# A change to a kernel

A Trainium2 kernel in raw Bass. Each change is traced through the code before it is run; then its result is given, and at the end why.

## The inputs

From the reference program:

~~~python
kernel_name = 'mk_macaron_d1_jaxref_r4_b3d023'
~~~

The reference program's inputs, by name, type and shape:

~~~text
L0_attn_x: float32 [2, 4096, 256]
L0_attn_Wk: float32 [256, 256]
L0_attn_bk: float32 [256]
L0_attn_Wv: float32 [256, 256]
L0_attn_bv: float32 [256]
L0_attn_ln_g: float32 [256]
L0_attn_ln_b: float32 [256]
L0_attn_Wo: float32 [256, 256]
L0_attn_bo: float32 [256]
L0_ffn_W_r: float32 [256, 256]
L0_ffn_W_k: float32 [256, 256]
L0_ffn_W_v: float32 [256, 256]
L0_ffn_mu_r: float32 [256]
L0_ffn_mu_k: float32 [256]
~~~

## The kernel

This version passes the check below. Parts that the changes do not touch are left out, as marked.

~~~python
from contextlib import ExitStack
import concourse.bass as bass
from concourse import mybir
F32 = mybir.dt.float32
F32R = mybir.dt.float32r
BF16 = mybir.dt.bfloat16
I32 = mybir.dt.int32
ALU = mybir.AluOpType
ACT = mybir.ActivationFunctionType
P = 128
LN_EPS = 1e-5
NORM_EPS = 1e-12
STAT = 6
def need(engine, semaphore, count):
    if isinstance(count, int) and count <= 0:
        return
    engine.wait_ge(semaphore, count)
def rounds(engine, n, peel, body):
    def has(first, left):
        return lambda b, d: (b + d >= 0 or not first) and b + d < 2 * (left + 1)
    body(0, has(True, peel))
    with engine.Fori(1, n - peel) as j:
        body(j, has(False, peel))
    for left in reversed(range(peel)):
        body(n - 1 - left, has(False, left))
def at(j, b, d):
    return j + (b + d) // 2, (b + d) % 2
def macaron(nc, x, w_kv, w_o, w_r, w_k, w_v, b_kv, b_o, columns, out):
    B, L, D = x.shape
    FC = D // P
    NT = L // P
    Q = D // 4
    CT = 4
    DT = 2
    CW = CT * P
    NJ = NT // CT
    NP = NT // 2
    NS = B * NJ
    MS = B * NP
    assert B == 2 and D == 2 * P and L % CW == 0
    with ExitStack() as ctx:
        def sb(name, shape, dt=F32):
            return ctx.enter_context(nc.sbuf_tensor(name, shape, dt))
        def sem(name):
            return ctx.enter_context(nc.semaphore(name))
        res = sb("res", [P, B * NT * D])
        wkv = sb("wkv", [P, FC, 2 * D])
        wo = sb("wo", [P, FC, D])
        wffn = sb("wffn", [P, 3, FC, D])
        wffn_hi = sb("wffn_hi", [P, 3, FC, D], F32R)
        wffn_lo = sb("wffn_lo", [P, 3, FC, D], F32R)
        cols = sb("cols", [P, 4 * FC])
        mur, muk, lng, lnb = (cols[:, i * FC:(i + 1) * FC] for i in range(4))
        lnb_rows = sb("lnb_rows", [P, FC, P])
        bias = sb("bias", [P, 3 * D])
        bias_rest = sb("bias_rest", [P, 3 * D])
        bias_mid = sb("bias_mid", [P, 3 * D], BF16)
        bias_part = sb("bias_part", [P, 3 * D], BF16)
        bias3 = sb("bias3", [P, 3 * D], BF16)
        ones = sb("ones", [P, P], BF16)
        ident = sb("ident", [P, P])
        upto = sb("upto", [P, P])
        after = sb("after", [P, P])
        zeros = sb("zeros", [P, D])
# ... lines 65 to 108 left out
        ret = sb("ret", [P, 2, 2, D])
        normed = sb("normed", [P, 2, D])
        normedT = sb("normedT", [P, FC, 2 * P])
        bank = [ctx.enter_context(nc.psum_tensor(f"bank{i}", [P, 2, 512], F32)) for i in range(4)]
        k_ps, v_ps = bank[1][:, :, :], bank[3][:, :, :]
        transpose_banks, receptance_banks = ([bank[i][:, :, :], bank[2 - i][:, :, :]] for i in (0, 2))
        v_tok = v_ps.rearrange("p h (t n) -> p (h t) n", n=D)
        t_bank = bank[0][:, 0, :].rearrange("p (f t) -> p f t", f=FC)
        o_bank = bank[0][:, 1, :].rearrange("p (t n) -> p t n", t=2)
        keys = [bank[1][:, b, :].rearrange("p (t n) -> p t n", t=2) for b in range(2)]
        values = [bank[2][:, b, :].rearrange("p (t n) -> p t n", t=2) for b in range(2)]
        memory = [bank[3][:, b, 0:D] for b in range(2)]
        def tiles(tile, n):
            return res[:, bass.ds(tile * D, n * D)].rearrange("p (t n) -> p t n", n=D)
        def rows(dram, b, j, n):
            return dram[b, bass.ds(j * (n * P), n * P), :].rearrange("(t p) n -> p t n", p=P)
        consts_in = sem("consts_in")
        late_consts_in = sem("late_consts_in")
        consts_pool = sem("consts_pool")
        setup = sem("setup")
        lnb_folded = sem("lnb_folded")
        weights_ready = sem("weights_ready")
        mem_ready = sem("mem_ready")
        shift_zeroed = sem("shift_zeroed")
        table_loaded = sem("table_loaded")
        x_in = [sem(f"x_in{b}") for b in range(2)]
        x_out = [sem(f"x_out{b}") for b in range(2)]
        FFN_SEMS = ["st_done", "stats_done", "var_done", "rstd_done", "shift_done", "xn_done", "xn_act_done", "T_done", "carry_done", "xnT_done",
                    "diff_done", "xk_done", "xkhi_done", "xklo_done", "xr_done", "xrhi_done", "xrlo_done", "k_done",
# ... lines 138 to 140 left out
        MEM_SEMS = ["st_done", "mv_done", "var_done", "std_done", "rstd_done", "scales_done", "xn_done", "T_done", "xnT_done",
# ... lines 142 to 149 left out
        def capped(count):
            return min(count, MS) if isinstance(count, int) else count
        def x_ready(engine, stage, b, j):
            if stage == 0:
                engine.wait_ge(x_in[b], 16 * (j + 1))
# ... lines 155 to 200 left out
        def ret_total(engine, j, b, i):
# ... lines 202 to 204 left out
            additions(engine, [(ret[:, b, i, :], rhalf[:, i, 0, :, :].rearrange("p c n -> p (c n)"),
                                rhalf[:, i, 1, :, :].rearrange("p c n -> p (c n)"), ALU.add)], ret_done[i])
        @block.sync
        def _(sp):
            def load_x(b, j):
                sp.dma_start(tiles(b * NT + j * CT, CT), rows(x, b, j, CT)).then_inc(x_in[b], 16)
            load_x(0, 0)
            for i, w in enumerate((w_k, w_r, w_v)):
                sp.dma_start(wffn[:, i, :, :], w.rearrange("(f p) n -> p f n", p=P)).then_inc(consts_in, 16)
            sp.dma_start(cols[:, :], columns).then_inc(consts_in, 16)
            load_x(1, 0)
            for dst, src in ((wkv[:, :, :], w_kv.rearrange("(f p) n -> p f n", p=P)),
                             (wo[:, :, :], w_o.rearrange("(f p) n -> p f n", p=P)),
                             (bias[:, 0:2 * D], b_kv.partition_broadcast(P)),
                             (bias[:, 2 * D:], b_o.partition_broadcast(P))):
                sp.dma_start(dst, src).then_inc(late_consts_in, 16)
            with sp.Fori(1, NJ) as j:
                for b in range(2):
                    sp.wait_ge(x_in[b], 16 * j)
                    load_x(b, j)
            done = ffn_sems[1]["res_done"]
            with sp.Fori(0, NJ) as j:
                for b in range(2):
                    sp.wait_ge(done, 2 * j + b + 1)
                    sp.dma_start(rows(out, b, j, CT), tiles(b * NT + j * CT, CT)).then_inc(x_out[b], 16)
            for b in range(2):
                sp.wait_ge(x_out[b], 16 * NJ)
        @block.vector
        def _(dve):
            own_steps = 0
            def own(instruction):
                nonlocal own_steps
                own_steps += 1
                instruction.then_inc(setup, 1)
                dve.wait_ge(setup, own_steps)
            def prepare_ffn():
                dve.wait_ge(consts_in, 16 * 4)
                own(nc.vector.tensor_scalar(wffn[:, 2, :, :], wffn[:, 2, :, :], 0.5, None, ALU.mult))
                own(nc.vector.tensor_copy(wffn_hi[:, :, :, :], wffn[:, :, :, :]))
                nc.vector.tensor_tensor(wffn_lo[:, :, :, :], wffn[:, :, :, :], wffn_hi[:, :, :, :].bitcast(F32),
                                        ALU.subtract).then_inc(weights_ready, 1)
            def prepare_memory():
                dve.wait_ge(late_consts_in, 16 * 4)
                own(nc.vector.tensor_copy(lnb_rows[:, :, :], lnb.unsqueeze(2).to_broadcast([P, FC, P])))
                own(nc.vector.memset(bias3[:, :], 0.0))
                nc.vector.memset(ones[:, :], 1.0).then_inc(lnb_folded, 1)
                dve.wait_ge(lnb_folded, 2)
                own(nc.vector.tensor_tensor(bias[:, 2 * D:], v_tok[:, 0, :], bias[:, 2 * D:], ALU.add))
                for f in range(FC):
                    nc.vector.tensor_scalar(wo[:, f, :], wo[:, f, :], lng[:, f:f + 1], None, ALU.mult)
                own(nc.vector.tensor_copy(bias_part[:, :], bias[:, :]))
                nc.vector.tensor_copy(bias3[0:1, :], bias_part[0:1, :])
                own(nc.vector.tensor_tensor(bias_rest[:, :], bias[:, :], bias_part[:, :], ALU.subtract))
                own(nc.vector.tensor_copy(bias_mid[:, :], bias_rest[:, :]))
                nc.vector.tensor_copy(bias3[32:33, :], bias_mid[32:33, :])
                own(nc.vector.tensor_tensor(bias_rest[:, :], bias_rest[:, :], bias_mid[:, :], ALU.subtract))
                own(nc.vector.tensor_copy(bias3[64:65, :], bias_rest[64:65, :]))
                nc.vector.tensor_scalar(eps4[:, :, 0:2], pos[:, :].rearrange("p (j i) -> p j i", i=2), LN_EPS, None, ALU.mult)
                nc.vector.memset(eps4[:, :, 2:4], LN_EPS).then_inc(mem_ready, 1)
            def ffn(stage):
                e = ffn_sems[stage]
                xT_ps = transpose_banks[stage]
                r_tok = receptance_banks[stage].rearrange("p h (t n) -> p (h t) n", n=D)
                def stats(j, b):
                    x_ready(dve, stage, b, j)
                    t = tiles(b * NT + j * CT, CT)
                    for i in range(CT):
                        last = nc.vector.bn_stats(st[:, b, i, :], t[:, i, :])
                    last.then_inc(e["st_done"], 1)
                def aggregate(j, b):
                    for i in range(CT):
                        last = nc.vector.bn_aggr(mv[:, b, i, :], st[:, b, i, :])
                    last.then_inc(e["stats_done"], 1)
                def normalize(j, b):
                    s = 2 * j + b
                    dve.wait_ge(e["rstd_done"], s + 1)
                    need(dve, e["T_done"], s - 1)
                    nc.vector.scalar_tensor_tensor(shift[:, b, DT:], mv[:, b, DT:, 0], -1.0, rstd[:, b, DT:],
                                                   ALU.mult, ALU.mult).then_inc(e["shift_done"], 1)
                    t = tiles(b * NT + j * CT, CT)
                    for i in range(DT):
                        last = nc.vector.tensor_scalar(xn[:, b, i, :], t[:, i, :], mv[:, b, i, 0:1], rstd[:, b, i:i + 1],
                                                       ALU.subtract, ALU.mult)
                    last.then_inc(e["xn_done"], 1)
                def difference(j, b):
                    s = 2 * j + b
                    dve.wait_ge(e["xnT_done"], s + 1)
                    need(dve, e["xr_done"], FC * s)
                    nc.vector.tensor_tensor(diff[:, :, :], xnT[:, b, :, 1:CW + 1], xnT[:, b, :, 0:CW],
                                            ALU.subtract).then_inc(e["diff_done"], 1)
                def mix(j, b, f, dst, mu, read, done):
                    s = 2 * j + b
                    dve.wait_ge(e["diff_done"], s + 1)
                    for semaphore in read:
                        need(dve, e[semaphore], s)
                    nc.vector.scalar_tensor_tensor(dst[:, f, :], diff[:, f, :], mu[:, f:f + 1], xnT[:, b, f, 0:CW],
                                                   ALU.mult, ALU.add).then_inc(e[done], 1)
                def square_low(j, b, o):
                    s = 2 * j + b
                    dve.wait_ge(e["kacthi_done"], 2 * s + o + 1)
                    nc.vector.tensor_tensor(kact_lo[:, o, :], kact[:, o, :], kact_hi[:, o, :].bitcast(F32),
                                            ALU.subtract).then_inc(e["kactlo_done"], 1)
                def gating(j, b):
                    s = 2 * j + b
                    dve.wait_ge(e["gate_done"], s + 1)
                    dve.wait_ge(e["v_done"], s + 1)
                    need(dve, e["res_done"], s)
                    nc.vector.tensor_tensor(gated, v_tok, gate, ALU.mult).then_inc(e["gated_done"], 1)
                def mix_key(j, b, f):
                    mix(j, b, f, xk, muk, ["xkhi_done", "xklo_done"], "xk_done")
                def mix_receptance(j, b, f):
                    mix(j, b, f, xr, mur, ["xrhi_done", "xrlo_done"], "xr_done")
                def own_wait(s):
                    dve.wait_ge(e["st_done"], s + 1)
                    nc.vector.memset(spare[:, :], 0.0)
                def stats_of(j, b):
                    stats(j, b)
                    own_wait(2 * j + b)
                    aggregate(j, b)
                def first_stats():
                    stats_of(0, 0)
                    stats_of(0, 1)
                def first_mix(meanwhile):
                    normalize(0, 0)
                    normalize(0, 1)
                    difference(0, 0)
                    mix_key(0, 0, 0)
                    mix_key(0, 0, 1)
                    meanwhile()
                    mix_receptance(0, 0, 0)
                    mix_receptance(0, 0, 1)
                    stats_of(1, 0)
                    stats_of(1, 1)
                def body(j, has):
                    for b in range(2):
                        nj, nb = at(j, b, 1)
                        mixing = has(b, 1)
                        if has(b, 2):
                            normalize(j + 1, b)
                        if has(b, -1):
                            gating(*at(j, b, -1))
                        if mixing:
                            difference(nj, nb)
                            mix_key(nj, nb, 0)
                            mix_key(nj, nb, 1)
                        square_low(j, b, 0)
                        square_low(j, b, 1)
                        if mixing:
                            mix_receptance(nj, nb, 0)
                            mix_receptance(nj, nb, 1)
                        if has(b, 4):
                            stats_of(j + 2, b)
                def steps():
                    rounds(dve, NJ, 2, body)
                def last_gating():
                    gating(NJ - 1, 1)
                return first_stats, first_mix, steps, last_gating
            def mem():
                def ln_stats(r, ret_at, res_at):
                    q = (ret_at or res_at)[1]
                    need(dve, m["res_done"], capped(r - 1))
                    need(dve, m["normed_done"], r - 5)
                    if ret_at is not None:
# ... lines 368 to 384 left out
                def ln_variance(r, ret_at, res_at):
# ... lines 386 to 388 left out
                    nc.vector.tensor_tensor(n_var[:, q, lo:hi], n_mv[:, q, lo:hi, 1],
                                            eps4[:, bass.ds(pj, 1), lo:hi].rearrange("p j i -> p (j i)"), ALU.add).then_inc(m["var_done"], 1)
                def ln_inverse(r, ret_at, res_at):
                    q, lo, hi = ln_span(ret_at, res_at)
# ... lines 393 to 412 left out
                def key_unit(j, b):
# ... lines 414 to 417 left out
                    nc.vector.tensor_tensor(khat[:, b, :, :].rearrange("p t (c n) -> p t c n", n=Q),
                                            keys[b].rearrange("p t (c n) -> p t c n", n=Q),
                                            kinv[:, :, :].unsqueeze(2).to_broadcast([P, 2, 4, Q]), ALU.mult).then_inc(m["khat_done"], 1)
                def all_products(dst, b, i, of, done):
                    nc.vector.tensor_tensor(
                        dst[:, i, :, :].rearrange("p (a b) n -> p a b n", a=4),
# ... lines 424 to 437 left out
                def residual(j, b):
                    s = 2 * j + b
                    dve.wait_ge(m["O_done"], s + 1)
                    dve.wait_ge(m["res_done"], s + 1)
                    t = tiles(b * NT + j * 2, 2)
                    nc.vector.tensor_tensor(t, o_bank, t, ALU.add).then_inc(m["x_done"], 1)
                def first_layernorms():
                    dve.wait_ge(ffn_sems[0]["res_done"], B)
# ... lines 446 to 459 left out
                def body(j, has):
                    for b in range(2):
                        s = 2 * j + b
                        if has(b, 1):
                            key_unit(*at(j, b, 1))
                            bind(*at(j, b, 1), 0)
                        retrieve(j, b, 0)
                        where = at(j, b, -1) if has(b, -1) else None, at(j, b, 3) if has(b, 3) else None
                        ln_stats(s + 3, *where)
                        dve.wait_ge(m["st_done"], s + 4)
                        if has(b, 1):
                            bind(*at(j, b, 1), 1)
                        ln_moments(s + 3, *where)
                        ret_halves(nc.vector, j, b, 0)
                        ln_variance(s + 3, *where)
                        ret_total(nc.vector, j, b, 0)
                        ln_inverse(s + 3, *where)
                        retrieve(j, b, 1)
                        ln_scales(s + 3, *where)
                        if has(b, 2):
                            key_max(j + 1, b)
                        if has(b, -2):
                            residual(j - 1, b)
                        if has(b, 2):
                            key_inverse(j + 1, b)
                def steps():
                    rounds(dve, NP, 2, body)
                def last_layernorm():
                    where = (NP - 1, 1), None
                    ln_stats(MS + 3, *where)
                    dve.wait_ge(m["st_done"], MS + 4)
                    residual(NP - 1, 0)
                    ln_all(MS + 3, *where)
                def last_residual():
                    residual(NP - 1, 1)
                return first_layernorms, first_bind, steps, last_layernorm, last_residual
            first_stats, first_mix, ffn_steps, last_gating = ffn(0)
            first_layernorms, first_bind, mem_steps, last_layernorm, last_residual = mem()
            first_stats()
            prepare_ffn()
            first_mix(lambda: None)
            prepare_memory()
            ffn_steps()
            first_layernorms()
            last_gating()
            first_bind()
            mem_steps()
            first_stats, first_mix, ffn_steps, last_gating = ffn(1)
            first_stats()
            last_layernorm()
            first_mix(last_residual)
            ffn_steps()
            last_gating()
        @block.scalar
        def _(act):
            tables = 0
            def load_table(function):
                nonlocal tables
                need(act, table_loaded, tables)
                nc.scalar.activation(spare_act[:, :], eps_tile[:, 0:1], function).then_inc(table_loaded, 1)
                tables += 1
            def ffn(stage):
                e = ffn_sems[stage]
                xT_ps = transpose_banks[stage]
                r_tok = receptance_banks[stage].rearrange("p h (t n) -> p (h t) n", n=D)
                def evict_xT(j, b, first):
                    s = 2 * j + b
                    act.wait_ge(e["T_done"], s + 1)
                    need(act, e["xr_done"], FC * (s - 1))
                    if not first:
                        nc.scalar.copy(xnT[:, b, :, 0:1], xnT[:, b, :, CW:CW + 1]).then_inc(e["carry_done"], 1)
                        act.wait_ge(e["carry_done"], s - 1)
                    nc.scalar.copy(xnT[:, b, :, 1:CW + 1], xT_ps).then_inc(e["xnT_done"], 1)
                def normalize(j, b):
                    s = 2 * j + b
                    act.wait_ge(e["shift_done"], s + 1)
                    t = tiles(b * NT + j * CT, CT)
                    for i in range(DT, CT):
                        last = nc.scalar.activation(xn[:, b, i, :], t[:, i, :], ACT.Identity, bias=shift[:, b, i:i + 1],
                                                    scale=rstd[:, b, i:i + 1])
                    last.then_inc(e["xn_act_done"], 1)
                def key_high(j, b):
                    s = 2 * j + b
                    act.wait_ge(e["xk_done"], FC * (s + 1))
                    need(act, e["k_done"], 2 * s)
                    nc.scalar.copy(xk_hi[:, :, :], xk[:, :, :]).then_inc(e["xkhi_done"], 1)
                def receptance_high(j, b):
                    s = 2 * j + b
                    act.wait_ge(e["xr_done"], FC * (s + 1))
                    need(act, e["r_done"], s)
                    nc.scalar.copy(xr_hi[:, :, :], xr[:, :, :]).then_inc(e["xrhi_done"], 1)
                def relu(j, b, o):
                    s = 2 * j + b
# ... lines 553 to 558 left out
                def square_high(j, b, o):
                    s = 2 * j + b
                    act.wait_ge(e["kact_done"], 2 * s + o + 1)
                    need(act, e["v_done"], s)
                    nc.scalar.copy(kact_hi[:, o, :], kact[:, o, :]).then_inc(e["kacthi_done"], 1)
                def key_activation(j, b):
                    relu(j, b, 0)
# ... lines 566 to 570 left out
                def sigmoid(j, b):
                    s = 2 * j + b
                    act.wait_ge(e["r_done"], s + 1)
                    need(act, e["gated_done"], s)
                    nc.scalar.activation(gate, r_tok, ACT.Sigmoid).then_inc(e["gate_done"], 1)
                def first_block():
                    evict_xT(0, 0, True)
                    normalize(0, 1)
                    evict_xT(0, 1, True)
                    load_table(ACT.Sigmoid)
                    key_high(0, 0)
                    receptance_high(0, 0)
                def body(j, has):
                    for b in range(2):
                        if has(b, 2):
                            normalize(j + 1, b)
                        key_activation(j, b)
                        if has(b, 1):
                            key_high(*at(j, b, 1))
                            receptance_high(*at(j, b, 1))
                        sigmoid(j, b)
                        if has(b, 2):
                            evict_xT(j + 1, b, False)
                def steps():
                    rounds(act, NJ, 2, body)
                return normalize, first_block, steps
            def mem():
                def std(r, q, lo, hi):
                    act.wait_ge(m["var_done"], r + 1)
                    nc.scalar.activation(n_std[:, q, lo:hi], n_var[:, q, lo:hi], ACT.Sqrt).then_inc(m["std_done"], 1)
                def normalize(j, b):
                    s = 2 * j + b
                    act.wait_ge(m["scales_done"], s + 1)
                    need(act, m["T_done"], s)
                    t = tiles(b * NT + j * 2, 2)
                    for i in range(2):
                        last = nc.scalar.activation(m_xn[:, i, :], t[:, i, :], ACT.Identity, bias=n_shift[:, b, 2 + i:3 + i],
                                                    scale=n_rstd[:, b, 2 + i:3 + i])
                    last.then_inc(m["xn_done"], 1)
# ... lines 610 to 615 left out
                def evict_xT(j, b):
                    s = 2 * j + b
                    act.wait_ge(m["T_done"], s + 1)
                    need(act, m["V_done"], s)
                    nc.scalar.copy(m_xnT[:, :, :], t_bank).then_inc(m["xnT_done"], 1)
                def key_square(j, b):
                    s = 2 * j + b
# ... lines 623 to 638 left out
                def evict_nT(j, b):
                    s = 2 * j + b
                    act.wait_ge(m["nT_done"], s + 1)
                    need(act, m["O_done"], s)
                    nc.scalar.copy(normedT[:, :, :], t_bank).then_inc(m["normedT_done"], 1)
                def first_keys():
                    load_table(ACT.Sqrt)
# ... lines 646 to 659 left out
                def body(j, has):
                    for b in range(2):
                        ahead, behind = has(b, 2), has(b, -2)
                        if behind:
                            ret_normalize(j - 1, b)
                        if ahead:
                            evict_xT(j + 1, b)
                            add_normalized(j + 1, b)
                            key_square(j + 1, b)
                        if behind:
                            evict_nT(j - 1, b)
                        std(2 * j + b + 3, 1 - b, 0 if has(b, -1) else 2, 4 if has(b, 3) else 2)
                        if ahead:
                            key_norm(j + 1, b)
                        if has(b, 3):
                            normalize(*at(j, b, 3))
                def steps():
                    rounds(act, NP, 2, body)
                    ret_normalize(NP - 1, 0)
                    evict_nT(NP - 1, 0)
                    std(MS + 3, 1, 0, 2)
                    ret_normalize(NP - 1, 1)
                def last_evict():
                    evict_nT(NP - 1, 1)
                return first_keys, steps, last_evict
            act.wait_ge(consts_pool, POOL_CONSTS)
            load_table(ACT.Sigmoid)
            normalize, first_block, ffn_steps = ffn(0)
            first_keys, mem_steps, last_evict = mem()
            normalize(0, 0)
            first_block()
            ffn_steps()
            first_keys()
            mem_steps()
            normalize, first_block, ffn_steps = ffn(1)
            normalize(0, 0)
            last_evict()
            act.wait_ge(shift_zeroed, 1)
            first_block()
            ffn_steps()
        @block.gpsimd
        def _(pool):
            def prepare():
                nc.gpsimd.memset(ident[:, :], 0.0)
                nc.gpsimd.memset(upto[:, :], 1.0)
                nc.gpsimd.memset(after[:, :], 1.0)
                nc.gpsimd.memset(zeros[:, :], 0.0)
                nc.gpsimd.memset(xnT[:, :, :, 0:1], 0.0)
                nc.gpsimd.memset(minus_half[:, :], -0.5)
                nc.gpsimd.memset(eps_tile[:, :], LN_EPS)
                nc.gpsimd.iota(pos[:, :], pattern=[[P, NT]], base=1, channel_multiplier=1).then_inc(consts_pool, 1)
                pool.wait_ge(consts_pool, 1)
                nc.gpsimd.affine_select(out=ident[:, :], in_=ident[:, :], compare_op=ALU.not_equal, fill=1.0,
                                        base=0, pattern=[[-1, P]], channel_multiplier=1)
                nc.gpsimd.affine_select(out=upto[:, :], in_=upto[:, :], compare_op=ALU.is_ge, fill=0.0,
                                        base=0, pattern=[[1, P]], channel_multiplier=-1)
                nc.gpsimd.affine_select(out=after[:, :], in_=after[:, :], compare_op=ALU.is_gt, fill=0.0,
                                        base=0, pattern=[[-1, P]], channel_multiplier=1).then_inc(consts_pool, 1)
            prepare()
            def ffn(stage):
                e = ffn_sems[stage]
                xT_ps = transpose_banks[stage]
                r_tok = receptance_banks[stage].rearrange("p h (t n) -> p (h t) n", n=D)
                def inverse_std(j, b):
                    s = 2 * j + b
                    pool.wait_ge(e["stats_done"], s + 1)
                    nc.gpsimd.tensor_tensor(rstd[:, b, :], mv[:, b, :, 1], eps_tile[:, :], ALU.add).then_inc(e["var_done"], 1)
                    pool.wait_ge(e["var_done"], s + 1)
                    nc.gpsimd.tensor_tensor(rstd[:, b, :], rstd[:, b, :], minus_half[:, :], ALU.pow).then_inc(e["rstd_done"], 1)
                def key_low(j, b):
                    s = 2 * j + b
                    pool.wait_ge(e["xkhi_done"], s + 1)
                    nc.gpsimd.tensor_tensor(xk_lo[:, :, :], xk[:, :, :], xk_hi[:, :, :].bitcast(F32),
                                            ALU.subtract).then_inc(e["xklo_done"], 1)
                def receptance_low(j, b):
                    s = 2 * j + b
                    pool.wait_ge(e["xrhi_done"], s + 1)
                    nc.gpsimd.tensor_tensor(xr_lo[:, :, :], xr[:, :, :], xr_hi[:, :, :].bitcast(F32),
                                            ALU.subtract).then_inc(e["xrlo_done"], 1)
                def residual(j, b):
                    s = 2 * j + b
                    pool.wait_ge(e["gated_done"], s + 1)
                    t = tiles(b * NT + j * CT, CT)
                    nc.gpsimd.tensor_tensor(t, t, gated, ALU.add).then_inc(e["res_done"], 1)
                inverse_std(0, 0)
                inverse_std(0, 1)
                key_low(0, 0)
                receptance_low(0, 0)
                inverse_std(1, 0)
                def body(j, has):
                    for b in range(2):
                        if has(b, 3):
                            inverse_std(*at(j, b, 3))
                        if has(b, -1):
                            residual(*at(j, b, -1))
                        if has(b, 1):
                            key_low(*at(j, b, 1))
                            receptance_low(*at(j, b, 1))
                rounds(pool, NJ, 2, body)
                residual(NJ - 1, 1)
            def mem():
                def key_sum(j, b):
                    s = 2 * j + b
                    pool.wait_ge(m["ksq_done"], s + 1)
                    need(pool, m["knorm_done"], s)
                    nc.gpsimd.tensor_tensor(ksum[:, :, :], ksq[:, :, 0:2 * Q], ksq[:, :, 2 * Q:4 * Q], ALU.add).then_inc(m["khalf_done"], 1)
                    pool.wait_ge(m["khalf_done"], s + 1)
                    nc.gpsimd.tensor_tensor(ksum[:, :, 0:Q], ksum[:, :, 0:Q], ksum[:, :, Q:2 * Q], ALU.add).then_inc(m["ksum_done"], 1)
                pool.wait_ge(ffn_sems[0]["xr_done"], FC * NS)
                nc.gpsimd.memset(xnT[:, :, :, 0:1], 0.0).then_inc(shift_zeroed, 1)
                key_sum(0, 0)
                bind_sum(nc.gpsimd, 0, 0, 0)
                key_sum(0, 1)
                bind_sum(nc.gpsimd, 0, 0, 1)
                def body(j, has):
                    for b in range(2):
                        if has(b, -1):
                            ret_sum(nc.gpsimd, *at(j, b, -1), 1)
                        if has(b, 1):
                            bind_sum(nc.gpsimd, *at(j, b, 1), 0)
                        if has(b, 2):
                            key_sum(j + 1, b)
                        if has(b, 1):
                            bind_sum(nc.gpsimd, *at(j, b, 1), 1)
                rounds(pool, NP, 2, body)
                ret_sum(nc.gpsimd, NP - 1, 1, 1)
            ffn(0)
            mem()
            ffn(1)
        @block.tensor
        def _(pe):
            def fold_bias():
                pe.wait_ge(lnb_folded, 1)
                for f in range(FC):
                    last = nc.tensor.matmul(v_tok[:, 0, :], lnb_rows[:, f, :], wo[:, f, :], start=f == 0, stop=f == FC - 1)
                last.then_inc(lnb_folded, 1)
            def parts(out_ap, high, low, f_high, f_low):
                n = 3 * FC
                k = 0
                for f in range(FC):
                    for w, v in ((high, f_high), (low, f_high), (high, f_low)):
                        last = nc.tensor.matmul(out_ap, w(f), v(f), start=k == 0, stop=k == n - 1)
                        k += 1
                return last
            def ffn(stage):
                e = ffn_sems[stage]
                xT_ps = transpose_banks[stage]
                r_tok = receptance_banks[stage].rearrange("p h (t n) -> p (h t) n", n=D)
                def transposes(j, b):
                    s = 2 * j + b
                    pe.wait_ge(e["xn_done"], s + 1)
                    pe.wait_ge(e["xn_act_done"], s + 1)
                    need(pe, e["xnT_done"], s)
                    for f in range(FC):
                        for i in range(CT):
                            last = nc.tensor.transpose(xT_ps[:, f, i * P:(i + 1) * P], xn[:, b, i, f * P:(f + 1) * P], ident[:, :])
                    last.then_inc(e["T_done"], 1)
                def key(j, b):
                    s = 2 * j + b
                    pe.wait_ge(e["xklo_done"], s + 1)
                    need(pe, e["relu_done"], 2 * s)
                    for o in range(FC):
                        parts(k_ps[:, o, :],
                              lambda f: wffn_hi[:, 0, f, o * P:(o + 1) * P], lambda f: wffn_lo[:, 0, f, o * P:(o + 1) * P],
                              lambda f: xk_hi[:, f, :], lambda f: xk_lo[:, f, :]).then_inc(e["k_done"], 1)
                def by_token(dst, x_hi, x_lo, w):
                    for i in range(CT):
                        last = parts(dst[:, i, :],
                                     lambda f: x_hi[:, f, i * P:(i + 1) * P], lambda f: x_lo[:, f, i * P:(i + 1) * P],
                                     lambda f: wffn_hi[:, w, f, :], lambda f: wffn_lo[:, w, f, :])
                    return last
                def receptance(j, b):
                    s = 2 * j + b
                    pe.wait_ge(e["xrlo_done"], s + 1)
                    need(pe, e["gate_done"], s)
                    by_token(r_tok, xr_hi, xr_lo, 1).then_inc(e["r_done"], 1)
                def value(j, b):
                    s = 2 * j + b
                    pe.wait_ge(e["kactlo_done"], 2 * s + 2)
                    need(pe, e["gated_done"], s)
                    by_token(v_tok, kact_hi, kact_lo, 2).then_inc(e["v_done"], 1)
                def body(j, has):
                    for b in range(2):
                        first = not has(b, -1)
                        key(j, b)
                        if stage == 0 and first:
                            fold_bias()
                        if stage == 1 and first:
                            pe.wait_ge(m["x_done"], MS)
                        receptance(j, b)
                        if has(b, 2):
                            transposes(j + 1, b)
                        if stage == 0 and first:
                            pe.wait_ge(mem_ready, 1)
                        value(j, b)
                def steps():
                    rounds(pe, NJ, 2, body)
                return transposes, steps
            def mem(ffn_transposes):
                def transposes(j, b):
                    s = 2 * j + b
                    pe.wait_ge(m["xn_done"], s + 1)
                    need(pe, m["xnT_done"], s)
                    need(pe, m["normedT_done"], s - 4)
                    for f in range(FC):
                        for i in range(2):
                            last = nc.tensor.transpose(t_bank[:, f, i * P:(i + 1) * P], m_xn[:, i, f * P:(f + 1) * P], ident[:, :])
                    last.then_inc(m["T_done"], 1)
                def project(dst, col, done):
                    for i in range(2):
                        for f in range(FC):
# ... lines 871 to 901 left out
                def output(j, b):
# ... lines 903 to 905 left out
                    for i in range(2):
                        for f in range(FC):
                            nc.tensor.matmul(o_bank[:, i, :], normedT[:, f, i * P:(i + 1) * P], wo[:, f, :],
                                             start=f == 0, stop=False)
                        last = nc.tensor.matmul(o_bank[:, i, :], ones[:, :], bias3[:, 2 * D:], start=False, stop=True)
                    last.then_inc(m["O_done"], 1)
                pe.wait_ge(ffn_sems[0]["relu_done"], FC * NS)
                for b in range(2):
                    transposes(0, b)
                    project_keys(0, b)
                    if b == 0:
                        pe.wait_ge(ffn_sems[0]["gate_done"], NS)
                    project_values(0, b)
# ... lines 919 to 921 left out
                def body(j, has):
                    for b in range(2):
                        sum_upto(j, b, 0)
                        if has(b, -1):
                            sum_after(*at(j, b, -1), 1)
                        if has(b, 2):
                            transposes(j + 1, b)
                            project_keys(j + 1, b)
                        sum_after(j, b, 0)
                        sum_upto(j, b, 1)
                        if has(b, -2):
                            ret_transposes(j - 1, b)
                            output(j - 1, b)
                        if has(b, 2):
                            project_values(j + 1, b)
# ... lines 937 to 940 left out
                ffn_transposes(0, 0)
                output(NP - 1, 1)
                ffn_transposes(0, 1)
            transposes, ffn_steps = ffn(0)
            pe.wait_ge(consts_pool, POOL_CONSTS)
            transposes(0, 0)
            transposes(0, 1)
            pe.wait_ge(weights_ready, 1)
            ffn_steps()
            transposes, ffn_steps = ffn(1)
            mem(transposes)
            ffn_steps()
POOL_CONSTS = 2
def kernel(L0_attn_x, L0_attn_Wk, L0_attn_bk, L0_attn_Wv, L0_attn_bv, L0_attn_ln_g, L0_attn_ln_b, L0_attn_Wo, L0_attn_bo,
           L0_ffn_W_r, L0_ffn_W_k, L0_ffn_W_v, L0_ffn_mu_r, L0_ffn_mu_k):
    import numpy as np
    import concourse.bacc as bacc
    from concourse.bass_utils import run_bass_kernel_spmd
    def by_component(a):
        a = np.asarray(a)
        return a.reshape(a.shape[0] // 4, 4, -1).transpose(1, 0, 2).reshape(a.shape)
    arrays = {
        "x": np.asarray(L0_attn_x),
        "w_kv": np.concatenate([by_component(L0_attn_Wk).T, by_component(L0_attn_Wv).T], axis=1),
        "w_o": by_component(np.asarray(L0_attn_Wo).T),
        "w_r": np.asarray(L0_ffn_W_r).T,
        "w_k": np.asarray(L0_ffn_W_k).T,
        "w_v": np.asarray(L0_ffn_W_v).T,
        "b_kv": np.concatenate([by_component(L0_attn_bk), by_component(L0_attn_bv)]),
        "b_o": np.asarray(L0_attn_bo),
        "columns": np.concatenate([v.reshape(-1, P).T for v in (np.asarray(L0_ffn_mu_r), np.asarray(L0_ffn_mu_k),
                                                                by_component(L0_attn_ln_g), by_component(L0_attn_ln_b))], axis=1),
    }
    arrays = {name: np.ascontiguousarray(a) for name, a in arrays.items()}
    nc = bacc.Bacc("TRN2", target_bir_lowering=False, num_devices=1)
    args = [nc.dram_tensor(name, a.shape, mybir.dt.from_np(a.dtype), kind="ExternalInput").ap() for name, a in arrays.items()]
    out = nc.dram_tensor("out", arrays["x"].shape, F32, kind="ExternalOutput").ap()
    macaron(nc, *args, out)
    r = run_bass_kernel_spmd(nc, [arrays], core_ids=[0])
    return r.results[0]["out"]
~~~

## The check

Each version is built for the chip and then run in the instruction-level simulator with its race detector on. The run must end, and the outputs must be finite and agree with the reference within bounds. A version can fail by a data race, a semaphore race, a deadlock, NaN or inf, wrong values, a read of memory that it has not written, or a refusal by the build. The simulator fills memory that was never written with NaN and refuses most reads of bytes that still belong to an earlier tile.

## Change 1, to the kernel above

~~~diff
--- before.py
+++ after.py
@@ -25,7 +25,7 @@
         body(n - 1 - left, has(False, left))
 def at(j, b, d):
     return j + (b + d) // 2, (b + d) % 2
-def macaron(nc, x, w_kv, w_o, w_r, w_k, w_v, b_kv, b_o, columns, out):
+def macaron(nc, x, w_kv, w_o, w_r, w_k, w_v, columns, out):
     B, L, D = x.shape
     FC = D // P
     NT = L // P
@@ -49,13 +49,12 @@
         wffn = sb("wffn", [P, 3, FC, D])
         wffn_hi = sb("wffn_hi", [P, 3, FC, D], F32R)
         wffn_lo = sb("wffn_lo", [P, 3, FC, D], F32R)
-        cols = sb("cols", [P, 4 * FC])
+        cols = sb("cols", [P, 7 * FC])
         mur, muk, lng, lnb = (cols[:, i * FC:(i + 1) * FC] for i in range(4))
-        lnb_rows = sb("lnb_rows", [P, FC, P])
-        bias = sb("bias", [P, 3 * D])
-        bias_rest = sb("bias_rest", [P, 3 * D])
-        bias_mid = sb("bias_mid", [P, 3 * D], BF16)
-        bias_part = sb("bias_part", [P, 3 * D], BF16)
+        bias = cols[:, 4 * FC:]
+        bias_rest = sb("bias_rest", [P, 3 * FC])
+        bias_part = sb("bias_part", [P, 2, 3 * FC], BF16)
+        bias_lines = sb("bias_lines", [P, 3 * FC, P])
         bias3 = sb("bias3", [P, 3 * D], BF16)
         ones = sb("ones", [P, P], BF16)
         ident = sb("ident", [P, P])
@@ -112,6 +111,7 @@
         bank = [ctx.enter_context(nc.psum_tensor(f"bank{i}", [P, 2, 512], F32)) for i in range(4)]
         k_ps, v_ps = bank[1][:, :, :], bank[3][:, :, :]
         transpose_banks, receptance_banks = ([bank[i][:, :, :], bank[2 - i][:, :, :]] for i in (0, 2))
+        v_flat = v_ps.rearrange("p h n -> p (h n)")
         v_tok = v_ps.rearrange("p h (t n) -> p (h t) n", n=D)
         t_bank = bank[0][:, 0, :].rearrange("p (f t) -> p f t", f=FC)
         o_bank = bank[0][:, 1, :].rearrange("p (t n) -> p t n", t=2)
@@ -127,6 +127,8 @@
         consts_pool = sem("consts_pool")
         setup = sem("setup")
         lnb_folded = sem("lnb_folded")
+        bias_lines_ready = sem("bias_lines_ready")
+        bias_rows_ready = sem("bias_rows_ready")
         weights_ready = sem("weights_ready")
         mem_ready = sem("mem_ready")
         shift_zeroed = sem("shift_zeroed")
@@ -209,15 +211,12 @@
             def load_x(b, j):
                 sp.dma_start(tiles(b * NT + j * CT, CT), rows(x, b, j, CT)).then_inc(x_in[b], 16)
             load_x(0, 0)
+            sp.dma_start(cols[:, :], columns).then_inc(consts_in, 16)
             for i, w in enumerate((w_k, w_r, w_v)):
                 sp.dma_start(wffn[:, i, :, :], w.rearrange("(f p) n -> p f n", p=P)).then_inc(consts_in, 16)
-            sp.dma_start(cols[:, :], columns).then_inc(consts_in, 16)
             load_x(1, 0)
-            for dst, src in ((wkv[:, :, :], w_kv.rearrange("(f p) n -> p f n", p=P)),
-                             (wo[:, :, :], w_o.rearrange("(f p) n -> p f n", p=P)),
-                             (bias[:, 0:2 * D], b_kv.partition_broadcast(P)),
-                             (bias[:, 2 * D:], b_o.partition_broadcast(P))):
-                sp.dma_start(dst, src).then_inc(late_consts_in, 16)
+            sp.dma_start(wo[:, :, :], w_o.rearrange("(f p) n -> p f n", p=P)).then_inc(late_consts_in, 16)
+            sp.dma_start(wkv[:, :, :], w_kv.rearrange("(f p) n -> p f n", p=P)).then_inc(late_consts_in, 16)
             with sp.Fori(1, NJ) as j:
                 for b in range(2):
                     sp.wait_ge(x_in[b], 16 * j)
@@ -237,28 +236,25 @@
                 own_steps += 1
                 instruction.then_inc(setup, 1)
                 dve.wait_ge(setup, own_steps)
-            def prepare_ffn():
+            def split_weights_high():
                 dve.wait_ge(consts_in, 16 * 4)
                 own(nc.vector.tensor_scalar(wffn[:, 2, :, :], wffn[:, 2, :, :], 0.5, None, ALU.mult))
                 own(nc.vector.tensor_copy(wffn_hi[:, :, :, :], wffn[:, :, :, :]))
-                nc.vector.tensor_tensor(wffn_lo[:, :, :, :], wffn[:, :, :, :], wffn_hi[:, :, :, :].bitcast(F32),
-                                        ALU.subtract).then_inc(weights_ready, 1)
+            def split_weights_low(first, end):
+                nc.vector.tensor_tensor(wffn_lo[:, first:end, :, :], wffn[:, first:end, :, :],
+                                        wffn_hi[:, first:end, :, :].bitcast(F32), ALU.subtract).then_inc(weights_ready, 1)
             def prepare_memory():
-                dve.wait_ge(late_consts_in, 16 * 4)
-                own(nc.vector.tensor_copy(lnb_rows[:, :, :], lnb.unsqueeze(2).to_broadcast([P, FC, P])))
-                own(nc.vector.memset(bias3[:, :], 0.0))
-                nc.vector.memset(ones[:, :], 1.0).then_inc(lnb_folded, 1)
-                dve.wait_ge(lnb_folded, 2)
-                own(nc.vector.tensor_tensor(bias[:, 2 * D:], v_tok[:, 0, :], bias[:, 2 * D:], ALU.add))
+                dve.wait_ge(lnb_folded, 1)
+                own(nc.vector.tensor_tensor(bias[:, 2 * FC:], v_ps[:, 0, 0:FC], bias[:, 2 * FC:], ALU.add))
+                own(nc.vector.tensor_copy(bias_part[:, 0, :], bias))
+                nc.vector.tensor_copy(bias_lines[:, :, 0], bias_part[:, 0, :])
+                own(nc.vector.tensor_tensor(bias_rest[:, :], bias, bias_part[:, 0, :], ALU.subtract))
+                own(nc.vector.tensor_copy(bias_part[:, 1, :], bias_rest[:, :]))
+                nc.vector.tensor_copy(bias_lines[:, :, 32], bias_part[:, 1, :])
+                nc.vector.tensor_tensor(bias_lines[:, :, 64], bias_rest[:, :], bias_part[:, 1, :],
+                                        ALU.subtract).then_inc(bias_lines_ready, 1)
                 for f in range(FC):
                     nc.vector.tensor_scalar(wo[:, f, :], wo[:, f, :], lng[:, f:f + 1], None, ALU.mult)
-                own(nc.vector.tensor_copy(bias_part[:, :], bias[:, :]))
-                nc.vector.tensor_copy(bias3[0:1, :], bias_part[0:1, :])
-                own(nc.vector.tensor_tensor(bias_rest[:, :], bias[:, :], bias_part[:, :], ALU.subtract))
-                own(nc.vector.tensor_copy(bias_mid[:, :], bias_rest[:, :]))
-                nc.vector.tensor_copy(bias3[32:33, :], bias_mid[32:33, :])
-                own(nc.vector.tensor_tensor(bias_rest[:, :], bias_rest[:, :], bias_mid[:, :], ALU.subtract))
-                own(nc.vector.tensor_copy(bias3[64:65, :], bias_rest[64:65, :]))
                 nc.vector.tensor_scalar(eps4[:, :, 0:2], pos[:, :].rearrange("p (j i) -> p j i", i=2), LN_EPS, None, ALU.mult)
                 nc.vector.memset(eps4[:, :, 2:4], LN_EPS).then_inc(mem_ready, 1)
             def ffn(stage):
@@ -321,20 +317,13 @@
                     stats(j, b)
                     own_wait(2 * j + b)
                     aggregate(j, b)
-                def first_stats():
-                    stats_of(0, 0)
-                    stats_of(0, 1)
                 def first_mix(meanwhile):
-                    normalize(0, 0)
-                    normalize(0, 1)
                     difference(0, 0)
                     mix_key(0, 0, 0)
                     mix_key(0, 0, 1)
                     meanwhile()
                     mix_receptance(0, 0, 0)
                     mix_receptance(0, 0, 1)
-                    stats_of(1, 0)
-                    stats_of(1, 1)
                 def body(j, has):
                     for b in range(2):
                         nj, nb = at(j, b, 1)
@@ -358,7 +347,7 @@
                     rounds(dve, NJ, 2, body)
                 def last_gating():
                     gating(NJ - 1, 1)
-                return first_stats, first_mix, steps, last_gating
+                return stats_of, normalize, first_mix, steps, last_gating
             def mem():
                 def ln_stats(r, ret_at, res_at):
                     q = (ret_at or res_at)[1]
@@ -493,21 +482,34 @@
                 def last_residual():
                     residual(NP - 1, 1)
                 return first_layernorms, first_bind, steps, last_layernorm, last_residual
-            first_stats, first_mix, ffn_steps, last_gating = ffn(0)
+            stats_of, normalize, first_mix, ffn_steps, last_gating = ffn(0)
             first_layernorms, first_bind, mem_steps, last_layernorm, last_residual = mem()
-            first_stats()
-            prepare_ffn()
+            nc.vector.memset(ones[:, :], 1.0)
+            stats_of(0, 0)
+            split_weights_high()
+            normalize(0, 0)
+            split_weights_low(0, 1)
+            stats_of(0, 1)
+            normalize(0, 1)
+            prepare_memory()
             first_mix(lambda: None)
-            prepare_memory()
+            split_weights_low(1, 3)
+            stats_of(1, 0)
+            stats_of(1, 1)
             ffn_steps()
             first_layernorms()
             last_gating()
             first_bind()
             mem_steps()
-            first_stats, first_mix, ffn_steps, last_gating = ffn(1)
-            first_stats()
+            stats_of, normalize, first_mix, ffn_steps, last_gating = ffn(1)
+            stats_of(0, 0)
+            stats_of(0, 1)
             last_layernorm()
+            normalize(0, 0)
+            normalize(0, 1)
             first_mix(last_residual)
+            stats_of(1, 0)
+            stats_of(1, 1)
             ffn_steps()
             last_gating()
         @block.scalar
@@ -577,7 +579,8 @@
                     evict_xT(0, 0, True)
                     normalize(0, 1)
                     evict_xT(0, 1, True)
-                    load_table(ACT.Sigmoid)
+                    if stage == 1:
+                        load_table(ACT.Sigmoid)
                     key_high(0, 0)
                     receptance_high(0, 0)
                 def body(j, has):
@@ -688,6 +691,8 @@
             first_keys, mem_steps, last_evict = mem()
             normalize(0, 0)
             first_block()
+            act.wait_ge(bias_rows_ready, 1)
+            nc.scalar.copy(bias3[:, :], v_flat[:, 0:3 * D]).then_inc(bias_rows_ready, 1)
             ffn_steps()
             first_keys()
             mem_steps()
@@ -704,6 +709,7 @@
                 nc.gpsimd.memset(upto[:, :], 1.0)
                 nc.gpsimd.memset(after[:, :], 1.0)
                 nc.gpsimd.memset(zeros[:, :], 0.0)
+                nc.gpsimd.memset(bias_lines[:, :, :], 0.0)
                 nc.gpsimd.memset(xnT[:, :, :, 0:1], 0.0)
                 nc.gpsimd.memset(minus_half[:, :], -0.5)
                 nc.gpsimd.memset(eps_tile[:, :], LN_EPS)
@@ -789,10 +795,17 @@
         @block.tensor
         def _(pe):
             def fold_bias():
-                pe.wait_ge(lnb_folded, 1)
-                for f in range(FC):
-                    last = nc.tensor.matmul(v_tok[:, 0, :], lnb_rows[:, f, :], wo[:, f, :], start=f == 0, stop=f == FC - 1)
+                pe.wait_ge(late_consts_in, 16)
+                for o in range(FC):
+                    for f in range(FC):
+                        last = nc.tensor.matmul(v_ps[:, 0, o:o + 1], wo[:, f, o * P:(o + 1) * P], lnb[:, f:f + 1],
+                                                start=f == 0, stop=f == FC - 1)
                 last.then_inc(lnb_folded, 1)
+            def bias_rows():
+                pe.wait_ge(bias_lines_ready, 1)
+                for c in range(3 * FC):
+                    last = nc.tensor.transpose(v_flat[:, c * P:(c + 1) * P], bias_lines[:, c, :], ident[:, :])
+                last.then_inc(bias_rows_ready, 1)
             def parts(out_ap, high, low, f_high, f_low):
                 n = 3 * FC
                 k = 0
@@ -843,14 +856,14 @@
                         first = not has(b, -1)
                         key(j, b)
                         if stage == 0 and first:
-                            fold_bias()
+                            pe.wait_ge(weights_ready, 2)
                         if stage == 1 and first:
                             pe.wait_ge(m["x_done"], MS)
                         receptance(j, b)
                         if has(b, 2):
                             transposes(j + 1, b)
                         if stage == 0 and first:
-                            pe.wait_ge(mem_ready, 1)
+                            pe.wait_ge(bias_rows_ready, 2)
                         value(j, b)
                 def steps():
                     rounds(pe, NJ, 2, body)
@@ -944,7 +957,9 @@
             transposes, ffn_steps = ffn(0)
             pe.wait_ge(consts_pool, POOL_CONSTS)
             transposes(0, 0)
+            fold_bias()
             transposes(0, 1)
+            bias_rows()
             pe.wait_ge(weights_ready, 1)
             ffn_steps()
             transposes, ffn_steps = ffn(1)
@@ -966,10 +981,10 @@
         "w_r": np.asarray(L0_ffn_W_r).T,
         "w_k": np.asarray(L0_ffn_W_k).T,
         "w_v": np.asarray(L0_ffn_W_v).T,
-        "b_kv": np.concatenate([by_component(L0_attn_bk), by_component(L0_attn_bv)]),
-        "b_o": np.asarray(L0_attn_bo),
         "columns": np.concatenate([v.reshape(-1, P).T for v in (np.asarray(L0_ffn_mu_r), np.asarray(L0_ffn_mu_k),
-                                                                by_component(L0_attn_ln_g), by_component(L0_attn_ln_b))], axis=1),
+                                                                by_component(L0_attn_ln_g), by_component(L0_attn_ln_b),
+                                                                by_component(L0_attn_bk), by_component(L0_attn_bv),
+                                                                np.asarray(L0_attn_bo))], axis=1),
     }
     arrays = {name: np.ascontiguousarray(a) for name, a in arrays.items()}
     nc = bacc.Bacc("TRN2", target_bir_lowering=False, num_devices=1)
~~~

### Trace

1. The hunks in order.
   - Arguments: `b_kv` and `b_o` go.
   - SBUF: `cols` becomes [P, 7*FC] = [128, 14]. `bias` is now its columns 8 to 13. `bias_rest` and `bias_part` shrink, `bias_lines` [128, 6, 128] F32 is new, and `lnb_rows` and `bias_mid` go.
   - PSUM view: `v_flat` covers bank[3], both halves.
   - Semaphores: `bias_lines_ready` and `bias_rows_ready` are new.
   - SP: the `columns` load moves ahead of the three FFN weights. `late_consts_in` is now raised by two loads, `wo` then `wkv`.
   - DVE: the weight split is divided, `prepare_memory` is rewritten, and the prologue of both stages is reordered.
   - ACT: the Sigmoid table load is kept in stage 1 only, and a copy PSUM to `bias3` is added.
   - Pool: a memset of `bias_lines`.
   - PE: `fold_bias` is rewritten and moved, `bias_rows` is added, and the waits in `body` change to `weights_ready` 2 and `bias_rows_ready` 2.
   - Host: the biases go into `columns`.

2. Consts. Four DMAs raise `consts_in` and `dve.wait_ge(consts_in, 16 * 4)` needs all of them, so their order does not matter. `cols` is [128, 14] and the host stacks seven vectors of 256 as 2 columns each, 14 in all. Sizes agree.

3. Does PE read `lnb` before it lands? `fold_bias` waits only for `late_consts_in`. Before it, `transposes(0, 0)` waits for `xn_done` 1. DVE raises that in `normalize(0, 0)`, which follows `split_weights_high()` and its wait for 64. The `xn_done` wait closes this.

4. DVE prologue.
   - `stats_of(0,0)` raises `stats_done` to 1. Pool `inverse_std(0,0)` raises `rstd_done` to 1, and `normalize(0,0)` waits for 1.
   - `split_weights_low(0, 1)` writes the low part of `w_k` and raises `weights_ready` to 1. It reads `wffn_hi` after its `own` wait.
   - `stats_of(0,1)` and `normalize(0,1)` follow with counts of 2.
   - `split_weights_low(1, 3)` raises `weights_ready` to 2 from the same engine.
   - PE reads index 0 in `key` after 1, and indices 1 and 2 only after 2. Closed by `pe.wait_ge(weights_ready, 2)` before `receptance`.

5. Is there a cycle among the engines?
   - DVE waits `lnb_folded` 1. PE raises it after `transposes(0,0)` and the `wo` load, both independent of what DVE still owes.
   - PE `transposes(0, 1)` needs `xn_done` 2 and `xn_act_done` 2, plus `xnT_done` 1. ACT runs `normalize(0,0)`, `evict_xT(0,0)`, `normalize(0,1)`, and DVE has issued both shifts before `prepare_memory`.
   - `bias_rows` waits `bias_lines_ready` 1, which needs only `lnb_folded`.
   - ACT reaches its copy after `receptance_high(0,0)`. Its DVE input from `first_mix` needs `xnT_done` 1, already raised. PE waits for `bias_rows_ready` 2 only before `value`. No cycle appears.

6. `bias_rows_ready`: PE raises it to 1, ACT waits for 1 and then raises it to 2, and PE waits for 2. The two increments are chained, so no wait can be met by the wrong one.

7. PSUM. `fold_bias` writes columns 0 and 1 of the first bank of bank[3]. DVE reads `v_ps[:, 0, 0:FC]` after `lnb_folded`. Six transposes of 128 columns then fill columns 0 to 767, four in one bank and two in the next, and none crosses a bank. DVE's read finished through `own` before `bias_lines_ready`. ACT's copy precedes `value`, which writes the same banks. The PSUM side is ordered. The groups for o=0 and o=1 are closed one before the other, so a start flag clears no open sum.

8. Values of the fold. Stationary `wo[:, f, o*P:(o+1)*P]`, moving `lnb[:, f:f+1]`: output partition m gets the sum over k of wo[k, o*P+m]*lnb[k], which matches the column form of `b_o`. The scaling of `wo` by `lng` comes after DVE's wait for `lnb_folded`. Transposed lines 0, 32 and 64 give rows 0, 32 and 64 of `bias3`, and the rest are the zeros from the Pool memset. That memset comes before the iota with `consts_pool`, and PE waited for `consts_pool` 2 before anything DVE depends on here. `ones` is set early on DVE. Arithmetic holds.

9. Does `pe.wait_ge(late_consts_in, 16)` prove that `wo` has landed?
   - SP issues `wo[:, :, :]` with +16 and directly after it `wkv[:, :, :]` with +16, with no wait between them. Both have 128 partitions.
   - The Trainium skill, DMA: Bandwidth & Descriptors, states that each participating engine adds its own 1 as its share lands, that completion is not FIFO per issuing engine, and that two in-flight DMAs sharing a semaphore can satisfy an intermediate threshold together.
   - Ten increments from `wo` and six from `wkv` make 16 while six shares of `wo` are missing. The total is 32, and 16 is a middle value reachable by either DMA.
   - The old text waited only for the full 64. `load_x` keeps one load per `x_in[b]` in flight through `sp.wait_ge(x_in[b], 16 * j)`. The new wait has no such guard.
   - `fold_bias` reads `wo` straight after it. This is a wait that different increments can meet.

10. Who now orders `wkv`? The old `dve.wait_ge(late_consts_in, 16 * 4)` covered it and is removed, and `bias` no longer loads through it. The diff adds no wait for 32. `project` is partly left out, but an unchanged wait for the old total of 64 could not be met by 32. On the printed lines, the PE reads of `wkv` in the memory layer have no wait for the `wkv` load's own full count before them. That may be a data race, met much later than step 9.

11. ACT table. Stage 0 dropped `load_table(ACT.Sigmoid)` in `first_block`; the call before `normalize(0, 0)` remains, and `tables` keeps counting each call. The counts stay consistent.

12. Ranking. The ambiguous wait for 16 on `late_consts_in` is present on every schedule and comes in PE's first block. The `wkv` read follows only in the memory layer. The forecast is a semaphore race, with a data race on `wkv` or `wo` as the nearest alternative.

Verdict before the run: it fails with a semaphore race (chance of passing: 6 in 100).

### Result

The version failed with a semaphore race.

~~~text
SemaphoreRace: PE (I-3209) waits for semaphore $101 late_consts_in >= 16, which can be met by SP (I-58) (incremented it to 16) and also by SP (I-59) (incremented it to 32): on hardware the wait may pass after either.
~~~

## Trying a fix

Step 9 found this fault: PE (I-3209) waits for late_consts_in >= 16, and SP (I-58) and SP (I-59) are the unordered wo and wkv loads. Each load needs its own semaphore; step 10's `wkv` reads get a PE wait before `project_keys`.

~~~diff
--- before.py
+++ after.py
@@ -125,4 +125,5 @@
         consts_in = sem("consts_in")
         late_consts_in = sem("late_consts_in")
+        wkv_in = sem("wkv_in")
         consts_pool = sem("consts_pool")
         setup = sem("setup")
@@ -217,5 +218,5 @@
             load_x(1, 0)
             sp.dma_start(wo[:, :, :], w_o.rearrange("(f p) n -> p f n", p=P)).then_inc(late_consts_in, 16)
-            sp.dma_start(wkv[:, :, :], w_kv.rearrange("(f p) n -> p f n", p=P)).then_inc(late_consts_in, 16)
+            sp.dma_start(wkv[:, :, :], w_kv.rearrange("(f p) n -> p f n", p=P)).then_inc(wkv_in, 16)
             with sp.Fori(1, NJ) as j:
                 for b in range(2):
@@ -923,4 +924,5 @@
                         last = nc.tensor.matmul(o_bank[:, i, :], ones[:, :], bias3[:, 2 * D:], start=False, stop=True)
                     last.then_inc(m["O_done"], 1)
+                pe.wait_ge(wkv_in, 16)
                 pe.wait_ge(ffn_sems[0]["relu_done"], FC * NS)
                 for b in range(2):
~~~

Only the wo load now raises late_consts_in, so 16 is its full count. Only the wkv load raises wkv_in, and PE waits for that full 16 before its first projection. SP issues the load without waiting on PE, so the new wait adds no cycle. One semaphore more is a small risk. Nobody on a printed line waits for mem_ready now, but later DVE increments follow the scaling of wo; a fault there, or in left-out lines, is the remaining risk. Chance of passing: 88 in 100.

The patched version passed the check.

The pass confirms that the split semaphores remove the reported race; the patched version was not run on a chip. The patch cures the fault and keeps the early fold. "Each load needs its own semaphore" is too strong: `fold_bias` could instead wait for the full 32, which would cover `wkv` too but tie the fold to that load. The wait on `wkv_in` was not tested alone.

## Why change 1 failed

A middle value of a semaphore that two DMAs in flight raise proves neither of them done; the rule is that of the Trainium skill's page DMA: Bandwidth & Descriptors. A chip could therefore run the fold matmuls on a partly loaded `wo`, so it would be harmed too (not run). The earlier kernel was protected because DVE waited for the full total of four loads, `16 * 4`.

The trace in hindsight. The forecast was right. Step 9 decided it, and its example of ten plus six making 16 recounts correctly. Step 1 is wrong in one clause: only stage 0's DVE prologue is reordered. In stage 1 the calls taken out of `first_stats` and `first_mix` are written out in the same order as before. The verdict does not rest on this.

Step 10 named a second possible fault, the `wkv` read without a wait of its own. The patched version does not have it, since `pe.wait_ge(wkv_in, 16)` stands before the memory layer. The first run stopped at the semaphore race, so that possible fault was not run alone; step 10 also leaned on the left-out part of `project`. That the patched version passes the check settles the doubts of steps 5 to 8 and 11 for the simulator only.

To carry over. When a wait counts only part of what the DMAs on one semaphore add, find the DMAs that it does not count. Such a DMA is safe when its increments are ordered after the wait, or after the increments that the wait counts; otherwise the wait races. Also list what each removed full-total wait protected, and find what now orders every one of those loads before its reads.
